# A change to a kernel

A Trainium2 kernel in raw Bass. Each change is traced through the code before it is run; then its result is given, and at the end why.

## The inputs

From the reference program:

~~~python
kernel_name = 'mk_prb_d1_jaxref_r8_616b84'
~~~

The reference program's inputs, by name, type and shape:

~~~text
L0_attn_x: float32 [4, 512, 128]
L0_attn_w_qkv: float32 [384, 128]
L0_attn_w_proj: float32 [128, 128]
L0_attn_b_proj: float32 [128]
L0_attn_rel_bias_table: float32 [32, 16]
L0_ffn_q_nw: float32 [255, 128]
L0_ffn_q_nb: float32 [255]
L0_ffn_q_w1: float32 [256, 128, 16]
L0_ffn_q_b1: float32 [256, 16]
L0_ffn_q_w2: float32 [256, 16, 128]
L0_ffn_q_b2: float32 [256, 128]
L0_ffn_k_nw: float32 [255, 128]
L0_ffn_k_nb: float32 [255]
L0_ffn_k_w1: float32 [256, 128, 16]
L0_ffn_k_b1: float32 [256, 16]
L0_ffn_k_w2: float32 [256, 16, 128]
L0_ffn_k_b2: float32 [256, 128]
L0_ffn_v_nw: float32 [255, 128]
L0_ffn_v_nb: float32 [255]
L0_ffn_v_w1: float32 [256, 128, 16]
L0_ffn_v_b1: float32 [256, 16]
L0_ffn_v_w2: float32 [256, 16, 128]
L0_ffn_v_b2: float32 [256, 128]
L0_ffn_f_nw: float32 [255, 128]
L0_ffn_f_nb: float32 [255]
L0_ffn_f_w1: float32 [256, 128, 16]
L0_ffn_f_b1: float32 [256, 16]
L0_ffn_f_w2: float32 [256, 16, 128]
L0_ffn_f_b2: float32 [256, 128]
~~~

## The kernel

This version passes the check below. Parts that the changes do not touch are left out, as marked.

~~~python
from contextlib import ExitStack
import concourse.bass as bass
from concourse import mybir
F32 = mybir.dt.float32
F32R = mybir.dt.float32r
BF16 = mybir.dt.bfloat16
I32 = mybir.dt.int32
ALU = mybir.AluOpType
ACT = mybir.ActivationFunctionType
X = mybir.AxisListType.X
P = 128
NB, NS = 4, 512
KT = NS // P
NT = NB * KT
H, D = 16, 8
HG = 4
HR = P // HG
NG = H // HG
BUCKETS = 32
SAT = 96
WIN = P + 2 * SAT
STRIP = 2 * NS - P
LEAVES, LW, NODES = 256, 16, 256
LB = P // LW
BLK = LEAVES // LB
TILES = NT + BLK
GT = 4
GROUPS = TILES // GT
GPS = GROUPS // NG
NTREE = 3
TF = 3
ROW = P + 4
WROW = 2 * P + 1
U = HG * KT
LAG = 6
SLOTS = U + LAG
STAGE_AT = [1, 2, 4, 6, 8, 9, 11, 13, 15, 16, 18, 20]
EPS_LN, EPS_SD = 1e-5, 1e-5
LOWEST = -3.0e38
C_ID, C_LQ, C_LK, C_HEAD, C_ONE, C_LEAF, C_B8, C_T, C_REV, C_N = 0, 128, 129, 130, 134, 138, 139, 171, 219, 347
CREDIT = {"ks": 1, "km": 1, "max": 2, "acc": 1, "osb": 1, "pv": 8, "p2": 17, "ot": 1, "pr": 1, "at": 1, "ex": 2,
          "yl": 1, "hh": 1, "hm": 1, "mk": 2, "yy": 1, "st": 16}
def window(kt):
    return max(0, P * kt - SAT), min(NS, P * kt + P + SAT)
def backward(a):
    (step, n), (one, cols) = a.ap
    return bass.AP(tensor=a.tensor, offset=a.offset + one * (cols - 1), ap=[[step, n], [-one, cols]])
def build(nc, x, wq, wk, wv, wp, bp, table, onehot, cf, cb, nw, nb, wl, b2, out):
    bias_hi = nc.dram_tensor("bias_hi", [H, 2 * NS], F32).ap()
    bias_lo = nc.dram_tensor("bias_lo", [H, 2 * NS], F32).ap()
    bias_bf = nc.dram_tensor("bias_bf", [H, 2 * NS], BF16).ap()
    xs = [nc.dram_tensor(f"xs{t}", [TILES * P, ROW], F32).ap() for t in range(NTREE)]
    ys = [nc.dram_tensor(f"ys{t}", [TILES * P, P], F32).ap() for t in range(NTREE)]
    ctx = ExitStack()
    with ctx:
        def sb(name, shape, dt=F32):
            return ctx.enter_context(nc.sbuf_tensor(name, shape, dt))
# ... lines 58 to 64 left out
        ks = sb("ks", [P, NS])
        pt = sb("pt", [P, 2, HG, NS])
        osb = sb("osb", [P, NS])
        v_all = sb("v_all", [P, NT, P])
        v_aug = sb("v_aug", [P, 2, KT, HG, HR])
        mx = sb("mx", [P, KT, P])
        att = sb("att", [P, KT, P])
        attT = sb("attT", [P, NS])
        acc = sb("acc", [P, NT, P])
# ... lines 74 to 82 left out
        xr = sb("xr", [P, NT, ROW])
        yt = sb("yt", [P, NTREE, NT, P])
# ... lines 85 to 88 left out
        hm = sb("hm", [P, GT, P])
        yl = sb("yl", [P, GT, P])
        low_s = sb("low_s", [P, 2, GT])
        slot = sb("slot", [P, NTREE + 1, NT], I32)
        leaf = sb("leaf", [P, NTREE + 1, NT], I32)
        ew = sb("ew", [P, (NTREE + 1) * TILES], I32)
        st = sb("st", [P, 8, NT])
        whole = sb("whole", [P, NT + BLK], I32)
        sm = sb("sm", [P, 5, TILES])
        flat = lambda a: a.rearrange("p a b -> p (a b)")
        t1, t2, t3 = flat(pt[:, 0]), flat(pt[:, 1]), flat(yt[:, 0])
        xn2T = flat(yt[:, 1])
        end = strip[:].rearrange("p a b -> p (a b)").bitcast(F32)
        tok = lambda a: a.rearrange("p (t c) -> p t c", c=P)
        f_hi = km[0:H, 0, 0:2].rearrange("p a b -> p (a b)")
        f_lo = km[0:H, 0, 2:4].rearrange("p a b -> p (a b)")
        f_bf = attT[0:H, :].bitcast(BF16)
        bpb = att[:, 0, :]
        tab_s = osb[0:BUCKETS, 0:H]
        ps = ctx.enter_context(nc.psum_tensor("ps", [P, 8, NS], F32))
        OB, WA, WB, BB = 4, 5, 6, 7
        bank = lambda i: ps[:, i, :]
        S = {n: ctx.enter_context(nc.semaphore(n)) for n in (
            "d_x d_c d_w d_u d_b d_f d_z d_n d_sc z_mx "
            "tick rt_in rt_out ones ln_sub ln_sq ln_out xT_ps xT_sb tab_ps tab_sb v_ps v_sb lg bit oh5 rk rt id wsc "
            "proj p1 mt p2 pv ot at pr h ex osb ats vr qs ks km max qs2 rc norm acc "
            "ld0 ld1 st xT xTs hh hr mk hm yy yl low "
            "g_y g_b t_ps t_sb s_ps s_mx s_ex pT_ps pT_sb o_ps y_sb y_add dv d_out").split()}
        LD = [S["ld0"], S["ld1"]]
        block = ctx.enter_context(nc.Block())
        @block.sync
        def _(sp):
            for n, k in CREDIT.items():
                sp.sem_inc(S[n], k)
            sp.dma_start(acc[:], x.rearrange("b (t p) c -> p (b t) c", p=P)).then_inc(S["d_x"], 16)
            sp.dma_start(cst[:], cf).then_inc(S["d_c"], 16)
            sp.dma_start(cbt[:], cb).then_inc(S["d_c"], 16)
            for i, t in enumerate((xTs, hr)):
                sp.dma_start(flat(t[0:BUCKETS]), onehot[:, i * NS:(i + 1) * NS]).then_inc(S["d_f"], 16)
            sp.dma_start(tab_s, table).then_inc(S["d_f"], 16)
            sp.dma_start(bpb, bass.AP(tensor=bp.tensor, offset=0, ap=[[0, P], [1, P]])).then_inc(S["d_w"], 16)
            for dst, src in ((wv_s, wv), (wp_s, wp), (wq_s, wq), (wk_s, wk)):
                sp.dma_start(dst[:], src).then_inc(S["d_w"], 16)
            for i, bucket in enumerate((BUCKETS // 2 - 1, BUCKETS - 1)):
                sp.dma_start(far[:, i, :], bass.AP(tensor=table.tensor, offset=bucket * H, ap=[[0, P], [1, H]])
# ... lines 134 to 145 left out
            for dst, tab in ((u_hi, bias_hi), (u_lo, bias_lo)):
                sp.dma_start(dst[:].bitcast(F32), bass.AP(tensor=tab.tensor, offset=NS - P - SAT,
                                                          ap=[[1, P], [2 * NS, H], [1, WIN]])).then_inc(S["d_u"], 16)
            sp.dma_start(strip[:], bass.AP(tensor=bias_bf.tensor, offset=0,
                                           ap=[[1, P], [2 * NS, H], [1, STRIP]])).then_inc(S["d_u"], 16)
            sp.wait_ge(S["ln_out"], 2)
            sp.dma_start(t3[:, 0:3 * NODES].rearrange("p (a n) -> p a n", n=NODES), nw[:, 0:3, :]).then_inc(S["d_n"], 16)
            sp.dma_start(t3[:, 3 * NODES:6 * NODES].rearrange("p (a n) -> p a n", n=NODES),
                         bass.AP(tensor=nb.tensor, offset=0, ap=[[0, P], [NODES, 3], [1, NODES]])).then_inc(S["d_n"], 16)
            def load(t, m, par, n):
                for k in range(GT):
                    e = sp.value_load(ew[0:1, bass.ds(n * GT + k, 1)], min_val=0, max_val=4 * BLK - 1)
                    sp.dma_start(wt[:, par, k, :], wl[bass.ds(e, 1), :, :].rearrange("a p c -> p (a c)")).then_inc(LD[par], 16)
                sp.dma_start(xl[:, par], xs[t][bass.ds(m * GT * P, GT * P), :].rearrange("(t p) c -> p t c", p=P)
                             ).then_inc(LD[par], 16)
            def store(t, m, n):
                sp.wait_ge(S["yl"], n + 1 + CREDIT["yl"])
                sp.dma_start(ys[t][bass.ds(m * GT * P, GT * P), :].rearrange("(t p) c -> p t c", p=P), yl[:]
                             ).then_inc(S["st"], 16)
            def tree(t, n0, following):
                with sp.Fori(0, GROUPS // 2 - 1) as i:
                    for par in range(2):
                        m = i * 2 + par
                        store(t, m, m + n0)
                        load(t, m + 2, par, m + (n0 + 2))
                if following is not None:
                    sp.wait_ge(S["d_sc"], 16 * NT * (following + 1))
                for par in range(2):
                    store(t, GROUPS - 2 + par, n0 + GROUPS - 2 + par)
                    if following is not None:
                        load(following, par, par, n0 + GROUPS + par)
            sp.wait_ge(S["d_sc"], 16 * NT)
            load(0, 0, 0, 0)
            load(0, 1, 1, 1)
            for t in range(NTREE):
                tree(t, t * GROUPS, t + 1 if t + 1 < NTREE else None)
            sp.wait_ge(S["acc"], NB + CREDIT["acc"])
            sp.dma_start(end[:, 0:NODES], nw[:, TF, :]).then_inc(S["d_n"], 16)
            sp.dma_start(end[:, NODES:2 * NODES], bass.AP(tensor=nb.tensor, offset=TF * NODES, ap=[[0, P], [1, NODES]])
                         ).then_inc(S["d_n"], 16)
            sp.wait_ge(S["d_sc"], 16 * NT * (TF + 1))
            load(0, 0, 0, TF * GROUPS)
            load(0, 1, 1, TF * GROUPS + 1)
            tree(0, TF * GROUPS, None)
            sp.wait_ge(S["g_b"], 16 * NT * 4)
            sp.dma_start(out.rearrange("b (t p) c -> p (b t) c", p=P), acc[:]).then_inc(S["d_out"], 16)
            sp.wait_ge(S["d_out"], 16)
        @block.gpsimd
        def _(pool):
            pool.memset(flat(mx[:]), 0.0).then_inc(S["z_mx"], 1)
            pool.memset(xr[:, :, P:ROW], 0.0).then_inc(S["ones"], 1)
            pool.memset(v_aug[:].rearrange("p a b c d -> p (a b c d)"), 1.0).then_inc(S["ones"], 1)
            def scatter(t):
                pool.wait_ge(S["id"], max(t + 1, NTREE))
                for k in range(NT):
                    pool.indirect_dma_start(out=xs[t % TF][:, :], out_offset=bass.IndirectOffsetOnAxis(ap=slot[:, t, k:k + 1], axis=0),
                                            in_=xr[:, k, :], in_offset=None).then_inc(S["d_sc"], 16)
                pool.wait_ge(S["d_sc"], 16 * NT * (t + 1))
            def gather(t, dst, add):
                pool.wait_ge(S["st"], 16 * GROUPS * (t + 1) + CREDIT["st"])
                for src, idx, g, op in ((ys[t % TF], slot, "g_y", ALU.add if add else ALU.bypass), (b2, leaf, "g_b", ALU.add)):
                    for k in range(NT):
                        pool.indirect_dma_start(out=dst[:, k, :], out_offset=None, in_=src[:, :],
                                                in_offset=bass.IndirectOffsetOnAxis(ap=idx[:, t, k:k + 1], axis=0),
                                                compute_op=op).then_inc(S[g], 16)
                    pool.wait_ge(S[g], 16 * NT * (t + 1))
            pool.wait_ge(S["d_z"], 16 * NTREE)
            for t in range(NTREE):
                scatter(t)
            for t in range(NTREE):
                gather(t, yt[:, t], False)
            scatter(TF)
            pool.wait_ge(S["y_add"], 1)
            gather(TF, acc, True)
        @block.vector
        def _(dve):
            V = nc.vector
            count = [0]
            def then(ins):
                count[0] += 1
                ins.then_inc(S["dv"], 1)
                dve.wait_ge(S["dv"], count[0])
            col = lambda c, n=1: cst[:, c:c + n]
            lg_bank = lambda k: bank(k).rearrange("p (t n) -> p t n", n=NODES)
            def norm(src, dst, k, diff, sq):
                then(V.tensor_reduce(st[:, k, :], src, X, ALU.add))
                then(V.tensor_scalar(st[:, k, :], st[:, k, :], -1.0 / P, None, ALU.mult))
                V.tensor_tensor(diff, src, st[:, k, :].unsqueeze(2).to_broadcast([P, NT, P]), ALU.add).then_inc(S["ln_sub"], 1)
                dve.wait_ge(S["ln_sq"], k // 2 + 1)
                then(V.tensor_reduce(st[:, k + 1, :], sq, X, ALU.add))
            def inverse_root(k, nth):
                v, r, e = st[:, k, :], st[:, 6, :], st[:, 7, :]
                dve.wait_ge(S["rt_in"], nth)
                dve.wait_ge(S["rt_out"], nth)
                then(V.reciprocal(r, st[:, 5, :]))
                then(V.tensor_tensor(e, r, r, ALU.mult))
                then(V.tensor_tensor(e, e, v, ALU.mult))
                then(V.tensor_scalar(e, e, -0.5, 1.5, ALU.mult, ALU.add))
                then(V.tensor_tensor(v, r, e, ALU.mult))
            dve.wait_ge(S["d_x"], 16)
            norm(acc[:], None, 0, tok(t1), tok(t2))
            V.tensor_scalar(st[:, 1, :], st[:, 1, :], 1.0 / P, EPS_LN, ALU.mult, ALU.add).then_inc(S["rt_in"], 1)
            inverse_root(1, 1)
            V.tensor_tensor(tok(t1), tok(t1), st[:, 1, :].unsqueeze(2).to_broadcast([P, NT, P]), ALU.mult).then_inc(S["ln_out"], 1)
            dve.wait_ge(S["ln_out"], 1)
            norm(tok(t1), None, 2, tok(t3), tok(t2))
            V.tensor_scalar(st[:, 3, :], st[:, 3, :], 1.0 / (P - 1), None, ALU.mult).then_inc(S["rt_in"], 1)
            dve.wait_ge(S["rt_out"], 2)
            then(V.tensor_scalar(st[:, 6, :], st[:, 5, :], 1e-18, None, ALU.max))
            then(V.reciprocal(st[:, 6, :], st[:, 6, :]))
            then(V.tensor_tensor(st[:, 6, :], st[:, 6, :], st[:, 3, :], ALU.mult))
            then(V.tensor_tensor(st[:, 6, :], st[:, 6, :], st[:, 5, :], ALU.add))
            V.tensor_scalar(st[:, 3, :], st[:, 6, :], 0.5, EPS_SD, ALU.mult, ALU.add).then_inc(S["rt_in"], 1)
            inverse_root(3, 3)
            V.tensor_tensor(xr[:, :, 0:P], tok(t3), st[:, 3, :].unsqueeze(2).to_broadcast([P, NT, P]), ALU.mult).then_inc(S["ln_out"], 1)
            dve.wait_ge(S["tab_ps"], 1)
            rev = ps[0:H, WA:WA + 2, :]
# ... lines 263 to 268 left out
            dve.wait_ge(S["d_c"], 32)
            V.tensor_copy(rev_r[:], col(C_REV, P)).then_inc(S["wsc"], 1)
            V.tensor_scalar(wq_s[:], wq_s[:], float(D) ** -0.5, None, ALU.mult).then_inc(S["wsc"], 1)
            V.tensor_tensor(acc[:], acc[:], bpb.unsqueeze(1).to_broadcast([P, NT, P]), ALU.add).then_inc(S["wsc"], 1)
            dve.wait_ge(S["ones"], 2)
            def route(t, nbv, bits, work):
# ... lines 275 to 330 left out
                dve.sem_inc(S["id"], 1)
# ... lines 332 to 338 left out
            def split_q(n, par):
                dve.wait_ge(S["h"], 2 * n + 1)
                dve.wait_ge(S["p2"], U * n + 1)
                V.scalar_tensor_tensor(qs[:, par], hq[:].bitcast(F32), col(C_LQ), bank(WA), ALU.mult, ALU.add
                                       ).then_inc(S["qs"], 1)
            def split_k(n, par):
                dve.wait_ge(S["h"], 2 * n + 2)
                dve.wait_ge(S["km"], HG * n + 1)
                V.scalar_tensor_tensor(ks[:], hq[:].bitcast(F32), col(C_LK), bank(WA), ALU.mult, ALU.add
                                       ).then_inc(S["ks"], 1)
                dve.wait_ge(S["ks"], n + 1 + CREDIT["ks"])
                for j in range(HG):
                    V.tensor_scalar(km[:, par, j], ks[:], col(C_HEAD + j), col(C_ONE + j), ALU.mult, ALU.add
                                    ).then_inc(S["km"], 1)
            def row_max(n, g, u):
                qt, j = divmod(u, HG)
                dve.wait_ge(S["p1"], U * n + u + 1)
                dve.sem_inc(S["tick"], 1)
                b0 = P * qt
                V.tensor_tensor_reduce(out=bank(u % 2), in0=bank(u % 2), in1=strip[:, HG * g + j, b0:b0 + NS],
                                       scale=1.0, scalar=LOWEST, op0=ALU.add, op1=ALU.max,
                                       accum_out=mx[:, qt, HR * j + 24:HR * j + 25]).then_inc(S["max"], 1)
            def sub_max(n, par):
                dve.wait_ge(S["mt"], n + 1)
                V.tensor_tensor(qs[:, par], qs[:, par].bitcast(F32), bank(WB), ALU.subtract).then_inc(S["qs2"], 1)
            def normalise(n, b, g):
# ... lines 365 to 367 left out
                o = bank(WB).rearrange("p (t j r) -> p t j r", t=KT, r=HR)
                V.reciprocal(rc[:], o[:, :, :, D]).then_inc(S["rc"], 1)
                dve.wait_ge(S["rc"], n + 1)
                a = att[:, :, g * HG * D:(g + 1) * HG * D].rearrange("p t (j d) -> p t j d", d=D)
                V.tensor_tensor(a, o[:, :, :, 0:D], rc[:].unsqueeze(3).to_broadcast([P, KT, HG, D]), ALU.mult
                                ).then_inc(S["norm"], 1)
            def add_out(b):
                dve.wait_ge(S["pr"], b + 1 + CREDIT["pr"])
                a = acc[:, bass.ds(b * KT, KT), :]
                V.tensor_tensor(a, a, bank(WB).rearrange("p (t c) -> p t c", c=P), ALU.add).then_inc(S["acc"], 1)
            def stage(k, n, half, par, t):
                if k == 0:
                    dve.wait_ge(LD[par], half * (16 * (GT + 1)) + 16 * (GT + 1))
                    dve.wait_ge(S["mk"], n + 1)
                    V.tensor_scalar(low_s[:, par, :].unsqueeze(2), xl[:, par, :, bass.ds(t + P, 1)], 1.0, None, ALU.mult).then_inc(S["low"], 1)
                elif k == 2:
                    dve.wait_ge(S["mk"], n + 1 + CREDIT["mk"])
                    dve.wait_ge(S["hr"], n + 1)
                    dve.wait_ge(S["yy"], n + CREDIT["yy"])
                    V.scalar_tensor_tensor(flat(hm[:]), bank(BB), col(C_LEAF), flat(hr[:]), ALU.is_equal, ALU.mult
                                           ).then_inc(S["hm"], 1)
                elif k == 3:
                    dve.wait_ge(S["yy"], n + 1 + CREDIT["yy"])
                    dve.wait_ge(S["st"], 16 * n + CREDIT["st"])
                    V.tensor_copy(flat(yl[:]), bank(BB)).then_inc(S["yl"], 1)
            def step(b, g, nxt, tree):
                n = b * NG + g
                par = g % 2
                sub_max(n, par)
                if nxt:
                    split_q(n + 1, 1 - par)
                    split_k(n + 1, 1 - par)
                if g > 0:
                    normalise(n - 1, b, g - 1)
                for slot_ in range(SLOTS):
                    if slot_ >= LAG and nxt:
                        row_max(n + 1, nxt[1], slot_ - LAG)
                    if tree is not None and slot_ in STAGE_AT:
                        r, k = divmod(STAGE_AT.index(slot_), 4)
                        i = GPS * g + r
                        stage(k, tree * GROUPS + i, tree * (GROUPS // 2) + i // 2, i % 2, tree)
                if g == NG - 1:
                    normalise(n, b, g)
                    add_out(b)
            dve.wait_ge(S["d_u"], 48)
            split_q(0, 0)
            split_k(0, 0)
            dve.wait_ge(S["d_z"], 16 * NTREE)
            for u in range(U):
                row_max(0, 0, u)
            with dve.Fori(0, NTREE) as b:
                for g in range(NG):
                    step(b, g, (b, g + 1) if g + 1 < NG else (b + 1, 0), b)
            for g in range(NG):
                step(NB - 1, g, (NB - 1, g + 1) if g + 1 < NG else None, None)
            for i in range(NT):
                dve.wait_ge(S["s_ps"], i + 1)
                V.tensor_reduce(st[:, 6, i:i + 1], bank(i % 2), X, ALU.max, negate=True).then_inc(S["s_mx"], 1)
                dve.wait_ge(S["o_ps"], i + 1)
                then(V.reciprocal(st[:, 7, i:i + 1], st[:, 5, i:i + 1]))
                V.scalar_tensor_tensor(xr[:, i, 0:P], ps[:, OB, (i % KT) * P:(i % KT + 1) * P], st[:, 7, i:i + 1],
                                       xr[:, i, 0:P], ALU.mult, ALU.add).then_inc(S["y_sb"], 1)
            dve.wait_ge(S["y_sb"], NT)
            V.tensor_tensor(acc[:], acc[:], xr[:, :, 0:P], ALU.add).then_inc(S["y_add"], 1)
            dve.wait_ge(S["d_n"], 64)
            nbf = end[:, NODES:2 * NODES]
            then(V.tensor_scalar(nbf, nbf, -1.0, None, ALU.mult))
            bits_f = end[:, 1024:3072].bitcast(BF16).rearrange("p (t n) -> p t n", n=NODES)
            route(TF, nbf, bits_f, end[:, 3072:5120])
            with dve.Fori(0, GROUPS // 2) as i:
                for par in range(2):
                    for k in range(4):
                        n = i * 2 + (NTREE * GROUPS + par)
                        stage(k, n, i + NTREE * GROUPS // 2, par, 0)
        @block.scalar
        def _(act):
            A = nc.scalar
            def root(nth, k):
                act.wait_ge(S["rt_in"], nth)
                A.activation(st[:, 5, :], st[:, k, :], ACT.Sqrt).then_inc(S["rt_out"], 1)
            for k, (src, dst) in enumerate(((t1, t2), (t3, t2))):
                act.wait_ge(S["ln_sub"], k + 1)
                A.activation(dst, src, ACT.Square).then_inc(S["ln_sq"], 1)
                if k == 0:
                    root(1, 1)
                else:
                    root(2, 3)
                    root(3, 3)
            for k in range(4):
                act.wait_ge(S["xT_ps"], k + 1)
                A.activation(xnT[:, k * NS:(k + 1) * NS], bank(k), ACT.Copy).then_inc(S["xT_sb"], 1)
            for k in range(4):
                act.wait_ge(S["v_ps"], k + 1)
                A.activation(flat(v_all[:, 4 * k:4 * k + 4, :]), bank(k), ACT.Copy).then_inc(S["v_sb"], 1)
            for k in range(4):
                act.wait_ge(S["xT_ps"], 4 + k + 1)
                A.activation(xn2T[:, k * NS:(k + 1) * NS], bank(4 + k), ACT.Copy).then_inc(S["xT_sb"], 1)
            def high(n, which):
                act.wait_ge(S["proj"], 2 * n + which + 1)
                if which == 0:
                    act.wait_ge(S["ks"], n + CREDIT["ks"])
                else:
                    act.wait_ge(S["qs"], n + 1)
                A.activation(hq[:], bank(WA), ACT.Copy).then_inc(S["h"], 1)
            def values(n, b, g, par):
                act.wait_ge(S["pv"], KT * n + 4)
                A.activation(v_aug[:, par, :, :, 0:D],
                             v_all[:, bass.ds(b * KT, KT), g * HG * D:(g + 1) * HG * D].rearrange("p t (j d) -> p t j d", d=D),
                             ACT.Copy).then_inc(S["vr"], 1)
            def exps(n, g, u):
                kt, j = divmod(u, HG)
                act.wait_ge(S["p2"], U * n + u + 1 + CREDIT["p2"])
                act.wait_ge(S["pv"], KT * n + kt - 1 + CREDIT["pv"])
                lo, hi = window(kt)
                cuts = [(a, b_, c) for a, b_, c in ((0, lo, far[:, 1, HG * g + j:HG * g + j + 1]), (lo, hi, 0.0),
# ... lines 483 to 485 left out
                last.then_inc(S["ex"], 1)
            def stage(k, n, par, func):
                if k == 0:
                    act.wait_ge(S["xT"], n + 1)
                    act.wait_ge(S["hh"], n + CREDIT["hh"])
                    A.activation(flat(xTs[:]), bank(BB), ACT.Copy).then_inc(S["xTs"], 1)
                elif k == 1:
                    act.wait_ge(S["hh"], n + 1 + CREDIT["hh"])
                    act.wait_ge(S["hm"], n + CREDIT["hm"])
                    for i in range(GT):
                        last = A.activation(hr[:, i, :], ps[:, BB, i * P:(i + 1) * P], func, bias=wt[:, par, i, 2 * P:WROW])
                    last.then_inc(S["hr"], 1)
            def step(b, g, nxt, tree):
                n = b * NG + g
                if nxt:
                    high(n + 1, 0)
                for slot_ in range(SLOTS):
                    if slot_ < U:
                        exps(n, g, slot_)
                    if slot_ == 1 and nxt:
                        high(n + 1, 1)
                    if slot_ == 10 and nxt:
                        values(n + 1, nxt[0], nxt[1], (g + 1) % 2)
                    if tree is not None and slot_ in STAGE_AT:
                        r, k = divmod(STAGE_AT.index(slot_), 4)
                        i = GPS * g + r
                        stage(k, tree * GROUPS + i, i % 2, ACT.Relu)
                act.wait_ge(S["pv"], KT * n + KT + CREDIT["pv"])
                act.wait_ge(S["ot"], n + CREDIT["ot"])
                A.activation(osb[:], bank(OB), ACT.Copy).then_inc(S["osb"], 1)
                if g == NG - 1:
                    act.wait_ge(S["at"], b + 1 + CREDIT["at"])
                    act.wait_ge(S["pr"], b + CREDIT["pr"])
                    A.activation(attT[:], bank(WB), ACT.Copy).then_inc(S["ats"], 1)
            act.wait_ge(S["ones"], 2)
            high(0, 0)
            high(0, 1)
            values(0, 0, 0, 0)
            act.wait_ge(S["d_b"], 48)
            act.wait_ge(S["wsc"], 3)
            with act.Fori(0, NTREE) as b:
                for g in range(NG):
                    step(b, g, (b, g + 1) if g + 1 < NG else (b + 1, 0), b)
            for g in range(NG):
                step(NB - 1, g, (NB - 1, g + 1) if g + 1 < NG else None, None)
            for t in range(8):
                act.wait_ge(S["t_ps"], t + 1)
                A.activation(flat(pt[:, t % 2])[:, t // 2 * NS:(t // 2 + 1) * NS], bank(t % 8), ACT.Copy,
                             scale=float(P) ** -0.5 if t % 2 == 0 else 1.0).then_inc(S["t_sb"], 1)
            for i in range(NT):
                act.wait_ge(S["s_mx"], i + 1)
                if i >= 1:
                    act.wait_ge(S["pT_ps"], i)
                A.activation(ks[:], bank(i % 2), ACT.Exp, bias=st[:, 6, i:i + 1], accum_out=st[:, 5, i:i + 1]
                             ).then_inc(S["s_ex"], 1)
                act.wait_ge(S["pT_ps"], i + 1)
                if i >= 1:
                    act.wait_ge(S["o_ps"], i)
                A.activation(osb[:], bank(2 + i % 2), ACT.Copy).then_inc(S["pT_sb"], 1)
            for k in range(4):
                act.wait_ge(S["xT_ps"], 8 + k + 1)
                A.activation(xnT[:, k * NS:(k + 1) * NS], bank(4 + k), ACT.Copy).then_inc(S["xT_sb"], 1)
            with act.Fori(0, GROUPS // 2) as i:
                for par in range(2):
                    for k in range(4):
                        stage(k, i * 2 + (NTREE * GROUPS + par), par, ACT.Gelu)
        @block.tensor
        def _(pe):
            T = nc.tensor
            ident = cst[:, C_ID:C_ID + P]
            quarter = lambda b_, k: ps[:, b_, k * P:(k + 1) * P]
            pe.wait_ge(S["d_f"], 48)
            for i, t in enumerate((xTs, hr)):
                b_ = WA + i
                last = T.matmul(ps[0:H, b_, :], tab_s, flat(t[0:BUCKETS]), start=True, stop=True)
            last.then_inc(S["tab_ps"], 1)
            pe.wait_ge(S["tab_sb"], 3)
            pe.wait_ge(S["d_c"], 32)
            def transposes(src, b0, done):
                for k in range(4):
                    for i in range(4):
                        last = T.transpose(quarter(b0 + k, i), src(4 * k + i), ident)
                    last.then_inc(S[done], 1)
            pe.wait_ge(S["ln_out"], 1)
            transposes(lambda i: tok(t1)[:, i, :], 0, "xT_ps")
# ... lines 571 to 577 left out
            transposes(lambda i: xr[:, i, 0:P], 4, "xT_ps")
            def logits(t, src, w):
                for k in range(8):
                    for i in range(2):
                        last = T.matmul(ps[:, k, i * NODES:(i + 1) * NODES], src[:, (2 * k + i) * P:(2 * k + i + 1) * P], w,
                                        start=True, stop=True)
                    last.then_inc(S["lg"], 1)
            def ranks(t, work):
                wb = work.bitcast(BF16)
                o = wb[:, 30 * NT:62 * NT].rearrange("p (t n) -> p t n", n=BLK)
                tri, ones = cbt[:, 0], cbt[:, 1]
                pe.wait_ge(S["oh5"], t + 1)
                T.matmul(bank(0), tri, wb[:, 30 * NT:62 * NT], start=True, stop=False)
                for i in range(NT - 1):
                    T.matmul(ps[:, 0, (i + 1) * BLK:], ones, o[:, i:i + 1, :].to_broadcast([P, NT - 1 - i, BLK]),
                             start=False, stop=i == NT - 2)
                for i in range(NT):
                    last = T.matmul(ps[:, 1, 0:BLK], ones, o[:, i, :], start=i == 0, stop=i == NT - 1)
                last.then_inc(S["rk"], 1)
# ... lines 597 to 604 left out
            def project(n, b, g, which):
                if which == 0:
                    pe.wait_ge(S["ks"], n + CREDIT["ks"])
                else:
                    pe.wait_ge(S["qs"], n + 1)
                T.matmul(bank(WA), (wq_s, wk_s)[which][:, g, :], xnT[:, bass.ds(b * NS, NS)], start=True, stop=True
                         ).then_inc(S["proj"], 1)
            def scores_q(n, u, par):
                qt, j = divmod(u, HG)
                if u == 0:
                    pe.wait_ge(S["qs"], n + 1)
                if u < HG:
                    pe.wait_ge(S["km"], HG * n + j + 1 + CREDIT["km"])
                pe.wait_ge(S["max"], U * n + u - 1 + CREDIT["max"])
                T.matmul(bank(u % 2), qs[:, par, qt * P:(qt + 1) * P], backward(km[:, par, j, :]), start=True, stop=True
                         ).then_inc(S["p1"], 1)
# ... lines 621 to 669 left out
            def stage(k, n, half, par):
                if k == 0:
                    pe.wait_ge(LD[par], half * (16 * (GT + 1)) + 16 * (GT + 1))
                    pe.wait_ge(S["yl"], n + CREDIT["yl"])
                    for i in range(GT):
                        last = T.transpose(quarter(BB, i), xl[:, par, i, 0:P], ident)
                    last.then_inc(S["xT"], 1)
                elif k == 1:
                    pe.wait_ge(S["xTs"], n + 1)
                    for i in range(GT):
                        last = T.matmul(quarter(BB, i), wt[:, par, i, 0:P], xTs[:, i, :], start=True, stop=True)
                    last.then_inc(S["hh"], 1)
                elif k == 2:
                    pe.wait_ge(S["hr"], n + 1)
                    pe.wait_ge(S["low"], n + 1)
                    for i in range(GT):
                        last = T.transpose(quarter(BB, i), low_s[:, par, i:i + 1].to_broadcast([P, P]), ident)
                    last.then_inc(S["mk"], 1)
                else:
                    pe.wait_ge(S["hm"], n + 1 + CREDIT["hm"])
                    for i in range(GT):
                        last = T.matmul(quarter(BB, i), hm[:, i, :], wt[:, par, i, P:2 * P], start=True, stop=True)
                    last.then_inc(S["yy"], 1)
            def step(b, g, nxt, tree):
                n = b * NG + g
                par = g % 2
                max_rows(n, b, g)
                if nxt:
                    project(n + 1, nxt[0], nxt[1], 0)
                for slot_ in range(SLOTS):
                    if slot_ < U:
                        scores_k(n, g, slot_, par)
                    if slot_ == 1 and nxt:
                        project(n + 1, nxt[0], nxt[1], 1)
                    if slot_ == 2 and g > 0:
                        tokens_first(n - 1, False)
                    if tree is not None and slot_ in STAGE_AT:
                        r, k = divmod(STAGE_AT.index(slot_), 4)
                        i = GPS * g + r
                        stage(k, tree * GROUPS + i, tree * (GROUPS // 2) + i // 2, i % 2)
                    if slot_ >= LAG and nxt:
                        scores_q(n + 1, slot_ - LAG, 1 - par)
                    if slot_ >= 6 and slot_ % 4 == 2 and slot_ // 4 <= KT:
                        weigh(n, slot_ // 4 - 1, par)
                if g == NG - 1:
                    tokens_first(n, True)
                    output(b)
            pe.wait_ge(S["wsc"], 3)
            pe.wait_ge(S["rt"], NTREE)
            project(0, 0, 0, 0)
            project(0, 0, 0, 1)
# ... lines 721 to 725 left out
                    step(b, g, (b, g + 1) if g + 1 < NG else (b + 1, 0), b)
            for g in range(NG):
                step(NB - 1, g, (NB - 1, g + 1) if g + 1 < NG else None, None)
            pe.wait_ge(S["acc"], NB + CREDIT["acc"])
            pe.wait_ge(S["g_b"], 16 * NT * 3)
            pe.wait_ge(S["yl"], NTREE * GROUPS + CREDIT["yl"])
            for t in range(8):
                for i in range(KT):
                    last = T.transpose(quarter(t, i), yt[:, t % 2, t // 2 * KT + i, :], ident)
                last.then_inc(S["t_ps"], 1)
            pe.wait_ge(S["t_sb"], 8)
            qT, kT = flat(pt[:, 0]), flat(pt[:, 1])
            for i in range(NT):
                b_ = i // KT
                if i >= 2:
                    pe.wait_ge(S["s_ex"], i - 1)
                T.matmul(bank(i % 2), qT[:, i * P:(i + 1) * P], kT[:, b_ * NS:(b_ + 1) * NS], start=True, stop=True
                         ).then_inc(S["s_ps"], 1)
                pe.wait_ge(S["s_ex"], i + 1)
                if i >= 2:
                    pe.wait_ge(S["pT_sb"], i - 1)
                for k in range(KT):
                    last = T.transpose(quarter(2 + i % 2, k), ks[:, k * P:(k + 1) * P], ident)
                last.then_inc(S["pT_ps"], 1)
                pe.wait_ge(S["pT_sb"], i + 1)
                if i >= KT:
                    pe.wait_ge(S["y_sb"], i - KT + 1)
                for k in range(KT):
                    last = T.matmul(quarter(OB, i % KT), osb[:, k * P:(k + 1) * P], yt[:, 2, b_ * KT + k, :],
                                    start=k == 0, stop=k == KT - 1)
                last.then_inc(S["o_ps"], 1)
            pe.wait_ge(S["y_sb"], NT)
            transposes(lambda i: xr[:, i, 0:P], 4, "xT_ps")
            pe.wait_ge(S["xT_sb"], 12)
            pe.wait_ge(S["d_n"], 64)
            logits(TF, xnT, end[:, 0:NODES])
            ranks(TF, end[:, 3072:5120])
            pe.wait_ge(S["rt"], TF + 1)
            with pe.Fori(0, GROUPS // 2) as i:
                for par in range(2):
                    for k in range(4):
                        stage(k, i * 2 + (NTREE * GROUPS + par), i + NTREE * GROUPS // 2, par)
def bucket_of(distance):
    import numpy as np
    edges = np.array([1, 2, 3, 4, 5, 6, 7, 8, 12, 16, 23, 32, 46, 64, 91])
    return (distance > 0) * (BUCKETS // 2) + np.searchsorted(edges, np.abs(distance), side="right")
def constants():
    import numpy as np
    p = np.arange(P)
    c = np.zeros((P, C_N), np.float32)
    c[:, C_ID:C_ID + P] = np.eye(P)
    c[:, C_LQ] = -((p % HR >= 2 * D) & (p % HR < 3 * D)).astype(np.float32)
    c[:, C_LK] = -((p % HR >= D) & (p % HR < 2 * D)).astype(np.float32)
    for j in range(HG):
# ... lines 780 to 789 left out
def kernel(**inp):
# ... lines 791 to 797 left out
    def spread(w_part, parts):
        o = np.zeros((P, NG, HG, HR), np.float32)
        v = w_part.T.reshape(P, NG, HG, D)
        for k in range(parts):
            o[:, :, :, k * D:(k + 1) * D] = v
        return o.reshape(P, NG, P)
# ... lines 804 to 807 left out
    wl = np.zeros((4, BLK, P, WROW), np.float32)
    b2 = np.zeros((4 * LEAVES, P), np.float32)
# ... lines 810 to 823 left out
    args = [nc.dram_tensor(f"in_{k}", v.shape, mybir.dt.from_np(v.dtype), kind="ExternalInput").ap() for k, v in arrays.items()]
    out = nc.dram_tensor("out", (NB, NS, P), F32, kind="ExternalOutput").ap()
# ... lines 826 to 829 left out
~~~

## The check

Each version is built for the chip and then run in the instruction-level simulator with its race detector on. The run must end, and the outputs must be finite and agree with the reference within bounds. A version can fail by a data race, a semaphore race, a deadlock, NaN or inf, wrong values, a read of memory that it has not written, or a refusal by the build. The simulator fills memory that was never written with NaN and refuses most reads of bytes that still belong to an earlier tile.

## Change 1, to the kernel above

~~~diff
--- before.py
+++ after.py
@@ -39,7 +39,11 @@
 LOWEST = -3.0e38
 C_ID, C_LQ, C_LK, C_HEAD, C_ONE, C_LEAF, C_B8, C_T, C_REV, C_N = 0, 128, 129, 130, 134, 138, 139, 171, 219, 347
 CREDIT = {"ks": 1, "km": 1, "max": 2, "acc": 1, "osb": 1, "pv": 8, "p2": 17, "ot": 1, "pr": 1, "at": 1, "ex": 2,
-          "yl": 1, "hh": 1, "hm": 1, "mk": 2, "yy": 1, "st": 16}
+          "yl": 1, "hh": 1, "hm": 1, "mk": 2, "yy": 1, "st": 16,
+          "f_xs": 2, "f_h": 2, "f_hr": 2, "f_hm": 2, "f_y": 2, "f_yl": 2, "f_st0": 16, "f_st1": 16}
+FG = 4
+F_PE = "x0 x1 h0 m0 x2 h1 m1 x3 y0 h2 m2 y1 h3 m3 y2 y3".split()
+F_DVE = "x0 x1 x2 m0 x3 m1 y0 m2 y1 m3 y2 y3".split()
 def window(kt):
     return max(0, P * kt - SAT), min(NS, P * kt + P + SAT)
 def backward(a):
@@ -105,6 +109,11 @@
         f_bf = attT[0:H, :].bitcast(BF16)
         bpb = att[:, 0, :]
         tab_s = osb[0:BUCKETS, 0:H]
+        b_ex, b_pT = (ks[:], flat(mx[:])), (osb[:], attT[:])
+        f_wt = end[:, 0:FG * GT * WROW].rearrange("p (q t c) -> p q t c", q=FG, c=WROW)
+        f_xl = end[:, FG * GT * WROW:FG * GT * (WROW + ROW)].rearrange("p (q t c) -> p q t c", q=FG, c=ROW)
+        f_xTs, f_hr, f_hm, f_yl = (tuple(pt[:, k // 2, k % 2 * 2 + i].rearrange("p (t c) -> p t c", c=P)
+                                         for i in range(2)) for k in range(4))
         ps = ctx.enter_context(nc.psum_tensor("ps", [P, 8, NS], F32))
         OB, WA, WB, BB = 4, 5, 6, 7
         bank = lambda i: ps[:, i, :]
@@ -113,9 +122,16 @@
             "tick rt_in rt_out ones ln_sub ln_sq ln_out xT_ps xT_sb tab_ps tab_sb v_ps v_sb lg bit oh5 rk rt id wsc "
             "proj p1 mt p2 pv ot at pr h ex osb ats vr qs ks km max qs2 rc norm acc "
             "ld0 ld1 st xT xTs hh hr mk hm yy yl low "
-            "g_y g_b t_ps t_sb s_ps s_mx s_ex pT_ps pT_sb o_ps y_sb y_add dv d_out").split()}
+            "fx0 fx1 fx2 fx3 fw0 fw1 fw2 fw3 f_st0 f_st1 f_x f_xs f_h f_hr f_m f_hm f_y f_yl "
+            "g_y g_b g_o0 g_o1 g_o2 g_o3 t_ps t_sb s_ps s_mx s_ex pT_ps pT_sb o_ps y_sb y_add dv d_out").split()}
         LD = [S["ld0"], S["ld1"]]
+        FX, FW = ([S[f"{n}{q}"] for q in range(FG)] for n in ("fx", "fw"))
+        FST = [S["f_st0"], S["f_st1"]]
         block = ctx.enter_context(nc.Block())
+        def f_weights(eng, m, q, tiles):
+            for k in tiles:
+                e = eng.value_load(ew[0:1, bass.ds(m * GT + (TF * TILES + k), 1)], min_val=0, max_val=4 * BLK - 1)
+                eng.dma_start(f_wt[:, q, k, :], wl[bass.ds(e, 1), :, :].rearrange("a p c -> p (a c)")).then_inc(FW[q], 16)
         @block.sync
         def _(sp):
             for n, k in CREDIT.items():
@@ -174,6 +190,9 @@
                     store(t, GROUPS - 2 + par, n0 + GROUPS - 2 + par)
                     if following is not None:
                         load(following, par, par, n0 + GROUPS + par)
+            def f_rows(m, q):
+                sp.dma_start(f_xl[:, q], xs[0][bass.ds(m * GT * P, GT * P), :].rearrange("(t p) c -> p t c", p=P)
+                             ).then_inc(FX[q], 16)
             sp.wait_ge(S["d_sc"], 16 * NT)
             load(0, 0, 0, 0)
             load(0, 1, 1, 1)
@@ -183,13 +202,30 @@
             sp.dma_start(end[:, 0:NODES], nw[:, TF, :]).then_inc(S["d_n"], 16)
             sp.dma_start(end[:, NODES:2 * NODES], bass.AP(tensor=nb.tensor, offset=TF * NODES, ap=[[0, P], [1, NODES]])
                          ).then_inc(S["d_n"], 16)
+            sp.wait_ge(S["id"], TF + 1)
+            for q in range(FG):
+                f_weights(sp, q, q, range(GT))
             sp.wait_ge(S["d_sc"], 16 * NT * (TF + 1))
-            load(0, 0, 0, TF * GROUPS)
-            load(0, 1, 1, TF * GROUPS + 1)
-            tree(0, TF * GROUPS, None)
-            sp.wait_ge(S["g_b"], 16 * NT * 4)
-            sp.dma_start(out.rearrange("b (t p) c -> p (b t) c", p=P), acc[:]).then_inc(S["d_out"], 16)
-            sp.wait_ge(S["d_out"], 16)
+            for q in range(FG):
+                f_rows(q, q)
+            def f_store(m, q):
+                sp.wait_ge(S["f_yl"], m + 1 + CREDIT["f_yl"])
+                sp.dma_start(ys[0][bass.ds(m * GT * P, GT * P), :].rearrange("(t p) c -> p t c", p=P), f_yl[q % 2]
+                             ).then_inc(FST[q % 2], 16)
+            with sp.Fori(0, GROUPS // FG - 1) as i:
+                for q in range(FG):
+                    m = i * FG + q
+                    sp.wait_ge(S["f_m"], m + 1)
+                    f_rows(m + FG, q)
+                    sp.wait_ge(S["f_y"], m + 1 + CREDIT["f_y"])
+                    f_weights(sp, m + FG, q, range(GT // 2))
+                    f_store(m, q)
+            for q in range(FG):
+                f_store(GROUPS - FG + q, q)
+            for b in range(NB):
+                sp.wait_ge(S[f"g_o{b}"], 16 * KT)
+                sp.dma_start(out[b].rearrange("(t p) c -> p t c", p=P), acc[:, b * KT:(b + 1) * KT, :]).then_inc(S["d_out"], 16)
+            sp.wait_ge(S["d_out"], 16 * NB)
         @block.gpsimd
         def _(pool):
             pool.memset(flat(mx[:]), 0.0).then_inc(S["z_mx"], 1)
@@ -201,22 +237,29 @@
                     pool.indirect_dma_start(out=xs[t % TF][:, :], out_offset=bass.IndirectOffsetOnAxis(ap=slot[:, t, k:k + 1], axis=0),
                                             in_=xr[:, k, :], in_offset=None).then_inc(S["d_sc"], 16)
                 pool.wait_ge(S["d_sc"], 16 * NT * (t + 1))
-            def gather(t, dst, add):
+            def fetch(dst, src, idx, op, done):
+                pool.indirect_dma_start(out=dst, out_offset=None, in_=src[:, :],
+                                        in_offset=bass.IndirectOffsetOnAxis(ap=idx, axis=0), compute_op=op).then_inc(done, 16)
+            def gather(t, dst):
                 pool.wait_ge(S["st"], 16 * GROUPS * (t + 1) + CREDIT["st"])
-                for src, idx, g, op in ((ys[t % TF], slot, "g_y", ALU.add if add else ALU.bypass), (b2, leaf, "g_b", ALU.add)):
+                for src, idx, g, op in ((ys[t], slot, "g_y", ALU.bypass), (b2, leaf, "g_b", ALU.add)):
                     for k in range(NT):
-                        pool.indirect_dma_start(out=dst[:, k, :], out_offset=None, in_=src[:, :],
-                                                in_offset=bass.IndirectOffsetOnAxis(ap=idx[:, t, k:k + 1], axis=0),
-                                                compute_op=op).then_inc(S[g], 16)
+                        fetch(dst[:, k, :], src, idx[:, t, k:k + 1], op, S[g])
                     pool.wait_ge(S[g], 16 * NT * (t + 1))
             pool.wait_ge(S["d_z"], 16 * NTREE)
             for t in range(NTREE):
                 scatter(t)
             for t in range(NTREE):
-                gather(t, yt[:, t], False)
+                gather(t, yt[:, t])
             scatter(TF)
             pool.wait_ge(S["y_add"], 1)
-            gather(TF, acc, True)
+            for k in range(NT):
+                fetch(acc[:, k, :], b2, leaf[:, TF, k:k + 1], ALU.add, S["g_b"])
+            pool.wait_ge(S["g_b"], 16 * NT * (TF + 1))
+            for q in range(2):
+                pool.wait_ge(FST[q], 16 * (GROUPS // 2) + CREDIT["f_st0"])
+            for k in range(NT):
+                fetch(acc[:, k, :], ys[0], slot[:, TF, k:k + 1], ALU.add, S[f"g_o{k // KT}"])
         @block.vector
         def _(dve):
             V = nc.vector
@@ -420,13 +463,16 @@
                     step(b, g, (b, g + 1) if g + 1 < NG else (b + 1, 0), b)
             for g in range(NG):
                 step(NB - 1, g, (NB - 1, g + 1) if g + 1 < NG else None, None)
-            for i in range(NT):
-                dve.wait_ge(S["s_ps"], i + 1)
-                V.tensor_reduce(st[:, 6, i:i + 1], bank(i % 2), X, ALU.max, negate=True).then_inc(S["s_mx"], 1)
-                dve.wait_ge(S["o_ps"], i + 1)
-                then(V.reciprocal(st[:, 7, i:i + 1], st[:, 5, i:i + 1]))
-                V.scalar_tensor_tensor(xr[:, i, 0:P], ps[:, OB, (i % KT) * P:(i % KT + 1) * P], st[:, 7, i:i + 1],
-                                       xr[:, i, 0:P], ALU.mult, ALU.add).then_inc(S["y_sb"], 1)
+            for i in range(NT + 3):
+                if i < NT:
+                    dve.wait_ge(S["s_ps"], i + 1)
+                    V.tensor_reduce(st[:, 6, i:i + 1], bank(i % 2), X, ALU.max, negate=True).then_inc(S["s_mx"], 1)
+                if i >= 3:
+                    r = i - 3
+                    dve.wait_ge(S["o_ps"], r + 1)
+                    then(V.reciprocal(st[:, 7, r:r + 1], st[:, 5, r:r + 1]))
+                    V.scalar_tensor_tensor(xr[:, r, 0:P], ps[:, OB, (r % KT) * P:(r % KT + 1) * P], st[:, 7, r:r + 1],
+                                           xr[:, r, 0:P], ALU.mult, ALU.add).then_inc(S["y_sb"], 1)
             dve.wait_ge(S["y_sb"], NT)
             V.tensor_tensor(acc[:], acc[:], xr[:, :, 0:P], ALU.add).then_inc(S["y_add"], 1)
             dve.wait_ge(S["d_n"], 64)
@@ -434,11 +480,24 @@
             then(V.tensor_scalar(nbf, nbf, -1.0, None, ALU.mult))
             bits_f = end[:, 1024:3072].bitcast(BF16).rearrange("p (t n) -> p t n", n=NODES)
             route(TF, nbf, bits_f, end[:, 3072:5120])
-            with dve.Fori(0, GROUPS // 2) as i:
-                for par in range(2):
-                    for k in range(4):
-                        n = i * 2 + (NTREE * GROUPS + par)
-                        stage(k, n, i + NTREE * GROUPS // 2, par, 0)
+            with dve.Fori(0, GROUPS // FG) as i:
+                for what in F_DVE:
+                    q = int(what[1])
+                    m, par = i * FG + q, q % 2
+                    if what[0] == "x":
+                        dve.wait_ge(S["f_x"], m + 1)
+                        dve.wait_ge(S["f_h"], m - 1 + CREDIT["f_h"])
+                        V.tensor_copy(flat(f_xTs[par]), bank(par)).then_inc(S["f_xs"], 1)
+                    elif what[0] == "m":
+                        dve.wait_ge(S["f_m"], m + 1)
+                        dve.wait_ge(S["f_hr"], m + 1 + CREDIT["f_hr"])
+                        dve.wait_ge(S["f_y"], m - 1 + CREDIT["f_y"])
+                        V.scalar_tensor_tensor(flat(f_hm[par]), bank(4 + par), col(C_LEAF), flat(f_hr[par]), ALU.is_equal, ALU.mult
+                                               ).then_inc(S["f_hm"], 1)
+                    else:
+                        dve.wait_ge(S["f_y"], m + 1 + CREDIT["f_y"])
+                        dve.wait_ge(FST[par], i * (16 * FG // 2) + (16 * (q // 2) + CREDIT["f_st0"]))
+                        V.tensor_copy(flat(f_yl[par]), bank(6 + par)).then_inc(S["f_yl"], 1)
         @block.scalar
         def _(act):
             A = nc.scalar
@@ -532,23 +591,41 @@
                 act.wait_ge(S["t_ps"], t + 1)
                 A.activation(flat(pt[:, t % 2])[:, t // 2 * NS:(t // 2 + 1) * NS], bank(t % 8), ACT.Copy,
                              scale=float(P) ** -0.5 if t % 2 == 0 else 1.0).then_inc(S["t_sb"], 1)
-            for i in range(NT):
-                act.wait_ge(S["s_mx"], i + 1)
+            for i in range(NT + 1):
+                if i < NT:
+                    act.wait_ge(S["s_mx"], i + 1)
+                    if i >= 2:
+                        act.wait_ge(S["pT_ps"], i - 1)
+                    A.activation(b_ex[i % 2], bank(i % 2), ACT.Exp, bias=st[:, 6, i:i + 1], accum_out=st[:, 5, i:i + 1]
+                                 ).then_inc(S["s_ex"], 1)
                 if i >= 1:
                     act.wait_ge(S["pT_ps"], i)
-                A.activation(ks[:], bank(i % 2), ACT.Exp, bias=st[:, 6, i:i + 1], accum_out=st[:, 5, i:i + 1]
-                             ).then_inc(S["s_ex"], 1)
-                act.wait_ge(S["pT_ps"], i + 1)
-                if i >= 1:
-                    act.wait_ge(S["o_ps"], i)
-                A.activation(osb[:], bank(2 + i % 2), ACT.Copy).then_inc(S["pT_sb"], 1)
+                    if i >= 3:
+                        act.wait_ge(S["o_ps"], i - 2)
+                    A.activation(b_pT[(i - 1) % 2], bank(2 + (i - 1) % 2), ACT.Copy).then_inc(S["pT_sb"], 1)
             for k in range(4):
                 act.wait_ge(S["xT_ps"], 8 + k + 1)
                 A.activation(xnT[:, k * NS:(k + 1) * NS], bank(4 + k), ACT.Copy).then_inc(S["xT_sb"], 1)
-            with act.Fori(0, GROUPS // 2) as i:
-                for par in range(2):
-                    for k in range(4):
-                        stage(k, i * 2 + (NTREE * GROUPS + par), par, ACT.Gelu)
+            def f_hidden(i, q):
+                m = i * FG + q
+                act.wait_ge(S["f_h"], m + 1 + CREDIT["f_h"])
+                act.wait_ge(S["f_hm"], m - 1 + CREDIT["f_hm"])
+                for k in range(GT):
+                    last = A.activation(f_hr[q % 2][:, k, :], ps[:, 2 + q % 2, k * P:(k + 1) * P], ACT.Gelu,
+                                        bias=f_wt[:, q, k, 2 * P:WROW])
+                last.then_inc(S["f_hr"], 1)
+            def f_next(i, q):
+                act.wait_ge(S["f_y"], i * FG + (q + 1 + CREDIT["f_y"]))
+                f_weights(act, i * FG + (q + FG), q, range(GT // 2, GT))
+            with act.Fori(0, GROUPS // FG - 1) as i:
+                for q in range(FG - 1):
+                    f_hidden(i, q)
+                f_next(i, 0)
+                f_hidden(i, FG - 1)
+                for q in range(1, FG):
+                    f_next(i, q)
+            for q in range(FG):
+                f_hidden(GROUPS // FG - 1, q)
         @block.tensor
         def _(pe):
             T = nc.tensor
@@ -735,25 +812,33 @@
                 last.then_inc(S["t_ps"], 1)
             pe.wait_ge(S["t_sb"], 8)
             qT, kT = flat(pt[:, 0]), flat(pt[:, 1])
-            for i in range(NT):
-                b_ = i // KT
+            def b_scores(i):
                 if i >= 2:
                     pe.wait_ge(S["s_ex"], i - 1)
-                T.matmul(bank(i % 2), qT[:, i * P:(i + 1) * P], kT[:, b_ * NS:(b_ + 1) * NS], start=True, stop=True
+                T.matmul(bank(i % 2), qT[:, i * P:(i + 1) * P], kT[:, i // KT * NS:(i // KT + 1) * NS], start=True, stop=True
                          ).then_inc(S["s_ps"], 1)
+            def b_weigh(i):
+                pe.wait_ge(S["pT_sb"], i + 1)
+                if i >= KT:
+                    pe.wait_ge(S["y_sb"], i - KT + 1)
+                for k in range(KT):
+                    last = T.matmul(quarter(OB, i % KT), b_pT[i % 2][:, k * P:(k + 1) * P], yt[:, 2, i // KT * KT + k, :],
+                                    start=k == 0, stop=k == KT - 1)
+                last.then_inc(S["o_ps"], 1)
+            b_scores(0)
+            b_scores(1)
+            for i in range(NT):
                 pe.wait_ge(S["s_ex"], i + 1)
                 if i >= 2:
                     pe.wait_ge(S["pT_sb"], i - 1)
                 for k in range(KT):
-                    last = T.transpose(quarter(2 + i % 2, k), ks[:, k * P:(k + 1) * P], ident)
+                    last = T.transpose(quarter(2 + i % 2, k), b_ex[i % 2][:, k * P:(k + 1) * P], ident)
                 last.then_inc(S["pT_ps"], 1)
-                pe.wait_ge(S["pT_sb"], i + 1)
-                if i >= KT:
-                    pe.wait_ge(S["y_sb"], i - KT + 1)
-                for k in range(KT):
-                    last = T.matmul(quarter(OB, i % KT), osb[:, k * P:(k + 1) * P], yt[:, 2, b_ * KT + k, :],
-                                    start=k == 0, stop=k == KT - 1)
-                last.then_inc(S["o_ps"], 1)
+                if i + 2 < NT:
+                    b_scores(i + 2)
+                if i >= 1:
+                    b_weigh(i - 1)
+            b_weigh(NT - 1)
             pe.wait_ge(S["y_sb"], NT)
             transposes(lambda i: xr[:, i, 0:P], 4, "xT_ps")
             pe.wait_ge(S["xT_sb"], 12)
@@ -761,10 +846,34 @@
             logits(TF, xnT, end[:, 0:NODES])
             ranks(TF, end[:, 3072:5120])
             pe.wait_ge(S["rt"], TF + 1)
-            with pe.Fori(0, GROUPS // 2) as i:
-                for par in range(2):
-                    for k in range(4):
-                        stage(k, i * 2 + (NTREE * GROUPS + par), i + NTREE * GROUPS // 2, par)
+            with pe.Fori(0, GROUPS // FG) as i:
+                for what in F_PE:
+                    q = int(what[1])
+                    m, par = i * FG + q, q % 2
+                    if what[0] == "x":
+                        pe.wait_ge(FX[q], i * 16 + 16)
+                        pe.wait_ge(S["f_xs"], m - 1 + CREDIT["f_xs"])
+                        for k in range(GT):
+                            last = T.transpose(quarter(par, k), f_xl[:, q, k, 0:P], ident)
+                        last.then_inc(S["f_x"], 1)
+                    elif what[0] == "h":
+                        pe.wait_ge(FW[q], i * (16 * GT) + 16 * GT)
+                        pe.wait_ge(S["f_xs"], m + 1 + CREDIT["f_xs"])
+                        pe.wait_ge(S["f_hr"], m - 1 + CREDIT["f_hr"])
+                        for k in range(GT):
+                            last = T.matmul(quarter(2 + par, k), f_wt[:, q, k, 0:P], f_xTs[par][:, k, :], start=True, stop=True)
+                        last.then_inc(S["f_h"], 1)
+                    elif what[0] == "m":
+                        pe.wait_ge(S["f_hm"], m - 1 + CREDIT["f_hm"])
+                        for k in range(GT):
+                            last = T.transpose(quarter(4 + par, k), f_xl[:, q, k, P:P + 1].to_broadcast([P, P]), ident)
+                        last.then_inc(S["f_m"], 1)
+                    else:
+                        pe.wait_ge(S["f_hm"], m + 1 + CREDIT["f_hm"])
+                        pe.wait_ge(S["f_yl"], m - 1 + CREDIT["f_yl"])
+                        for k in range(GT):
+                            last = T.matmul(quarter(6 + par, k), f_hm[par][:, k, :], f_wt[:, q, k, P:2 * P], start=True, stop=True)
+                        last.then_inc(S["f_y"], 1)
 def bucket_of(distance):
     import numpy as np
     edges = np.array([1, 2, 3, 4, 5, 6, 7, 8, 12, 16, 23, 32, 46, 64, 91])
~~~

### Trace

1. Hunks in order.
- CREDIT gains eight f_ semaphores, and FG, F_PE and F_DVE are new.
- Views are added: b_ex = ks / mx, b_pT = osb / attT, f_wt and f_xl over `end`, and four f_ pairs over pt.
- 22 semaphores and `f_weights` are added.
- sp: the last tree gets its own prologue, two-trip loop, tail stores and four output DMAs.
- pool: the final gather is split into b2 first (g_b), then ys[0] (g_o0..3).
- DVE, ACT and PE: phase B is skewed, with DVE reading OB three trips later.
- DVE, ACT and PE: the final tree is pipelined over banks 0/1, 2/3, 4/5 and 6/7.

2. Sizes. strip is [P, H, STRIP] viewed as F32. With STRIP = 896 and BF16 (bits `rev`/DMA from bias_bf) it holds 16*896/2 = 7168 words. f_wt takes 16*257 = 4112 words and f_xl takes 16*132 = 2112, ending at 6224. This fits. The pt pairs are pt[:,0,0..1], pt[:,0,2..3], pt[:,1,0..1] and pt[:,1,2..3], all disjoint. TILES = 48, GROUPS = 12, three rounds of four.

3. Does f_wt overwrite route's data? It covers nw (0:256), the bias (256:512), bits (1024:3072) and part of work (3072:5120). sp waits `S["id"], TF + 1`, and route ends with `dve.sem_inc(S["id"], 1)`. PE's logits and ranks reads precede that through lg and rk. f_xl additionally waits d_sc. The body of route is left out. The old path to ew ran only through id, pool and d_sc, so id already had to cover ew. The printed lines show no later reader of that region.

4. Phase B on PE. b_scores(0) and (1) fill banks 0 and 1. At i=0 PE waits s_ex 1, transposes, and runs b_scores(2), which needs s_ex 1. At i=1 it waits s_ex 2, transposes, runs scores 3 and then weigh 0 on pT_sb 1. ACT trip 1 runs exp 1 and then copy 0 after pT_ps 1, so this proceeds. At i=5, weigh 4 needs y_sb 1, given by DVE trip 3 after o_ps 1. At the end weigh 15 needs pT_sb 16, from ACT trip 16 with pT_ps 16 and o_ps 14. No cycle.

5. Phase B buffers. exp(i) overwrites b_ex[i%2] after `pT_ps, i - 1`, which means transposes of i-2 are done. Copy i-1 overwrites its b_pT after `o_ps, i - 2`, meaning weigh i-3 is done. Bank 2+par is reused after pT_sb i-1. Each st column belongs to one i. mx and attT were last read by PE before the scores, and ACT reaches them through s_ps and s_mx. Their old contents are not read again in the printed lines.

6. Does DVE's read of OB meet PE's write of OB? weigh(j) waits only `y_sb, i - KT + 1`, that is, reads up to j-4. DVE trip j reads quarter j-3, so reads j-3..j-1 and weigh(j) have no semaphore edge. The bytes are disjoint (different 128-column quarters). The bank and quadrants are the same, though, and the Trainium skill says such an overlap in time raises PSUM_COLLISION even on disjoint columns. The old loop excluded it because the next s_mx followed the read on DVE.

7. Would they overlap in time? DVE's read of quarter r starts once o_ps r+1 arrives, provided its earlier max is done. Before weigh(r+1), PE must still do transposes(r+2) after s_ex r+3, then scores(r+4) over 512 columns. DVE has a reciprocal and a 128-column operation. In steady state the read lands in that gap. At the tail, weigh(14) and weigh(15) lack scores between them, but weigh(15) waits for copy 15, hence transposes 15 and an ACT pass. Overlap is therefore unlikely, though no edge excludes it. Whether the detector judges the bank by order or by actual overlap is not shown. This remains open.

8. has_written in OB: start clears the bank's bits, but groups run one after another on PE and finished quarters keep their data. This closes.

9. Final tree, bank reuse. x(m) waits f_xs `m - 1 + 2`, so the copy of m-2 is done. h waits f_hr, m waits f_hm and y waits f_yl in the same way. Bank 0 at x0 follows `rt, TF + 1`. The same distance guards f_xTs (f_h), f_hr (f_hm), f_hm (f_y) and f_yl (FST).

10. Round 0 order. PE runs x0 x1 h0 m0, then x2 needs one f_xs. DVE x2 needs h0, already issued. y0 needs DVE m0, which follows x2. PE x3 precedes y0 and needs two copies, which are present. m2 on DVE needs y0. PE y2 needs hm 3 and DVE y0, and y3 needs hm 4 and DVE y1. ACT runs hidden 0,1,2, then f_next(0) on y0, then hidden 3. PE's y0 does not need hidden 3. No cycle.

11. Refill. Group 4 rows wait f_m 1, after PE's x0 and m0 read f_xl. Weights wait f_y 1, which implies h0, y0, hm and ACT's bias reads are all done. sp fills tiles 0 and 1, ACT tiles 2 and 3. FW[q] reaches 64 per round and the next round's DMAs start only after the current wait passed, so mixed queues cannot satisfy it early. FX gets 16 per round. The largest ew index is 11*4+144+3 = 191, below 192. ACT's read of ew follows f_y, hence id.

12. Stores. Parity par at trip i needs 32i + 16(q//2) + 16, that is, all earlier same-parity stores plus credit. Pool waits 16*6 + 16 on each. The sp loop covers m 0..7 and the tail 8..11. DVE y2 needs store 0, which sp issues after DVE y0.

13. Pool and output. b2 adds come after y_add and are waited to 16*16*4 before the ys[0] adds, so the two accumulates do not overlap. Each g_o gets 64, matching `16 * KT`. ys[0]'s old reads ended before g_b 768, which PE awaited.

14. Operands. The mask transposes read column P of f_xl, the column the old stage selected with t = 0. The removed low_s copy was only needed for a dynamic column. GPSIMD touches no PSUM, and ACT may issue DMAs.

15. Weighing: every byte-level hazard and every wait cycle closes, and the counts agree. The riskiest access is DVE's read of OB beside weigh(r+1). Its bytes are closed by `pe.wait_ge(S["y_sb"], i - KT + 1)`, while the bank itself is separated only by timing. A pass is the likelier result, with a bank conflict as the leading alternative.

Verdict before the run: it passes the check (chance of passing: 66 in 100).

### Result

The version failed with a data race.

~~~text
PsumBankConflict: PSUM bank conflict (core 0): DVE READ(ps) and the earlier PE WRITE(ps) both use PSUM bank 4, partitions 0-31, and nothing orders them: the earlier instruction is PE instruction #2299 and engine DVE is only synchronized with PE instructions through #2290.
Prior Instruction I-7274 :  PE Matmult out=[dt.float32@ps_set+2176:[[4096, 128], [1, 128]]] in=[dt.float32@yt_set+4480:[[6144, 128], [1, 128]], dt.float32@attT_set+384:[[512, 128], [1, 128]]] start_tensor_calc=False stop_tensor_calc=True tile_size=(128, 128) tile_position=(0, 0)  update:S[o_ps]++1
Current Instruction I-3554 : DVE TensorScalarPtr wait:S[dv]>=115 out=[dt.float32@xr_set:[[2112, 128], [1, 128]]] in=[dt.float32@ps_set+2048:[[4096, 128], [1, 128]], dt.float32@st_set+112:[[128, 128], [1, 1]], dt.float32@xr_set:[[2112, 128], [1, 128]]] op0=AluOpType.mult reverse0=False op1=AluOpType.add reverse1=False apply_transpose=False is_tensor_scalar_addr=False is_scalar_tensor_tensor=True is_tensor_tensor_scan=False negate_second_output=False  update:S[y_sb]++1
~~~

## Trying a fix

Step 6 found it: PE #2299 is the last matmul of weigh(1) (ps+2176), against DVE's read of quarter 0 at ps+2048, both bank 4. Each needs exclusive bank use; banks 5 to 7 are idle here, so rotating over four banks makes the existing y_sb distance sufficient.

~~~diff
--- before.py
+++ after.py
@@ -472,5 +472,5 @@
                     dve.wait_ge(S["o_ps"], r + 1)
                     then(V.reciprocal(st[:, 7, r:r + 1], st[:, 5, r:r + 1]))
-                    V.scalar_tensor_tensor(xr[:, r, 0:P], ps[:, OB, (r % KT) * P:(r % KT + 1) * P], st[:, 7, r:r + 1],
+                    V.scalar_tensor_tensor(xr[:, r, 0:P], ps[:, OB + r % KT, 0:P], st[:, 7, r:r + 1],
                                            xr[:, r, 0:P], ALU.mult, ALU.add).then_inc(S["y_sb"], 1)
             dve.wait_ge(S["y_sb"], NT)
@@ -823,5 +823,5 @@
                     pe.wait_ge(S["y_sb"], i - KT + 1)
                 for k in range(KT):
-                    last = T.matmul(quarter(OB, i % KT), b_pT[i % 2][:, k * P:(k + 1) * P], yt[:, 2, i // KT * KT + k, :],
+                    last = T.matmul(quarter(OB + i % KT, 0), b_pT[i % 2][:, k * P:(k + 1) * P], yt[:, 2, i // KT * KT + k, :],
                                     start=k == 0, stop=k == KT - 1)
                 last.then_inc(S["o_ps"], 1)
~~~

Each weigh(i) now owns bank 4 + i % 4. Its write precedes the read through o_ps, and the next write there, weigh(i + 4), waits for that read through y_sb. Banks 5 to 7 are free once t_sb reaches 8, and the later transposes into banks 4 to 7 wait for y_sb 16. No wait changes, so no new cycle arises. The remaining risk is the final tree, which the failed run did not reach, and its left-out route lines. Chance of passing: 83 in 100.

The patched version passed the check.

The run confirms that a bank per `r % KT` passes the check, final tree included; the patched version was not run on a chip. The patch cures the fault and keeps every wait and the three-trip skew, at the price of three more PSUM banks in this phase. Both hunks belong together. The try's words "exclusive bank use" are too strict: an order between the two accesses is enough, and the bank can then be shared. In `b_weigh`, waiting for `y_sb` at `i` when `i >= 1` would also order the pair, but PE could then no longer start a weigh beside DVE's read of the quarter before it. That variant was not run.

## Why change 1 failed

The deciding rule is in the message and the Trainium skill: engines must be ordered per bank and quadrant, whatever the columns. Before the change, DVE's read came ahead of its next `s_mx`, which gated `s_ex`, the next transposes and the next weigh. After it, DVE reads quarter r only in trip r + 3, and nothing that `b_weigh(r + 1)` waits for follows that read. On a chip, overlap in time raises `PSUM_COLLISION` and can spoil the read; nothing prevents that overlap, though its occurrence was not run.

The trace in hindsight. Step 6 found the pair and its missing edge, but its range is one read too wide. Read j-3 comes before the maximum of trip j+1 on DVE, and that maximum gates `s_ex` j+2, the transposes of j+1 and so `b_weigh(j)`; only at j = 15 is there no such maximum. Step 7 then went wrong: "In steady state the read lands in that gap" puts an unmeasured timing in place of an order. The read of r may come late behind the maximum of trip r + 3, and no wait of PE up to `b_weigh(r + 1)` bounds that delay. The step's argument for the tail fails too: transposes 15 run before `b_weigh(14)`, so they put nothing between it and `b_weigh(15)`, and ACT's copy 15 waits for `o_ps` 14 only, so it may run beside `b_weigh(14)`.

The last doubt of step 7, whether the detector judges "by order or by actual overlap", is answered by the message: "nothing orders them". The skill's rule to guard PSUM with semaphores by bank × quadrant asks for such an order. Following `b_weigh(1)` back through `pT_sb`, `s_ex` and `s_mx` 3 would have shown that no edge reaches the read of r = 0.

Step 15 admitted that the bank is "separated only by timing" and still forecast a pass.

To carry over. When a software pipeline moves a PSUM access, check for an order, through semaphores and program order, between it and every other engine's access to that bank and quadrant, reads and disjoint columns included. An expected time gap is not such a path.
